# A change to a kernel

A Trainium2 kernel in raw Bass. Each change is traced through the code before it is run; then its result is given, and at the end why.

## The inputs

From the reference program:

~~~python
kernel_name = 'mk_vit_tower_cls_d2_tok_img768_r4_ea8677'
~~~

The reference program's inputs, by name, type and shape:

~~~text
x: float32 [32, 3, 96, 96]
cls_tok: float32 [1, 1, 192]
L0_tok_W: float32 [768, 192]
L0_tok_b: float32 [192]
L0_tok_positions: float32 [1, 192, 14, 14]
L0_tok_cls_embedding: float32 [1, 1, 192]
L0_attn_A_w1: float32 [192, 384]
L0_attn_A_b1: float32 [384]
L0_attn_A_w2: float32 [384, 16]
L0_attn_A_b2: float32 [16]
L0_attn_B_w1: float32 [192, 384]
L0_attn_B_b1: float32 [384]
L0_attn_B_w2: float32 [384, 16]
L0_attn_B_b2: float32 [16]
L0_attn_C_w1: float32 [192, 384]
L0_attn_C_b1: float32 [384]
L0_attn_C_w2: float32 [384, 16]
L0_attn_C_b2: float32 [16]
L0_attn_d_w1: float32 [192, 192]
L0_attn_d_b1: float32 [192]
L0_attn_d_w2: float32 [192, 192]
L0_attn_d_b2: float32 [192]
L0_attn_D_param: float32 [192]
L0_attn_log_dt: float32 [192]
L0_ffn_Wr: float32 [8, 192]
L0_ffn_Wi: float32 [8, 768, 192]
L0_ffn_bi: float32 [8, 768]
L0_ffn_Wo: float32 [8, 192, 768]
L0_ffn_bo: float32 [8, 192]
L1_attn_down_W: float32 [192, 96]
L1_attn_down_b: float32 [96]
L1_attn_up_W: float32 [96, 192]
L1_attn_up_b: float32 [192]
L1_attn_f_in_W: float32 [96, 384]
L1_attn_f_conv_w: float32 [192, 4]
L1_attn_f_conv_b: float32 [192]
L1_attn_f_xproj_W: float32 [192, 56]
L1_attn_f_dt_W: float32 [24, 192]
L1_attn_f_dt_b: float32 [192]
L1_attn_f_A_log: float32 [192, 16]
L1_attn_f_D: float32 [192]
L1_attn_f_out_W: float32 [192, 96]
L1_attn_f_ln_g: float32 [96]
L1_attn_f_ln_b: float32 [96]
L1_attn_b_in_W: float32 [96, 384]
L1_attn_b_conv_w: float32 [192, 4]
L1_attn_b_conv_b: float32 [192]
L1_attn_b_xproj_W: float32 [192, 56]
L1_attn_b_dt_W: float32 [24, 192]
L1_attn_b_dt_b: float32 [192]
L1_attn_b_A_log: float32 [192, 16]
L1_attn_b_D: float32 [192]
L1_attn_b_out_W: float32 [192, 96]
L1_attn_b_ln_g: float32 [96]
L1_attn_b_ln_b: float32 [96]
L1_ffn_router_w: float32 [8, 192]
L1_ffn_router_b: float32 [8]
L1_ffn_expert_w: float32 [8, 192, 192]
L1_ffn_expert_b: float32 [8, 192]
~~~

## The kernel

This version passes the check below. Parts that the changes do not touch are left out, as marked.

~~~python
import numpy as np
import concourse.bass as bass
from concourse import mybir
from contextlib import ExitStack
BATCH, SEQ, D = 32, 38, 192
GROUPS = 4
IMG = BATCH // GROUPS
T = IMG * SEQ
HALF = T // 2
GRID = 6
NP = GRID * GRID
KP, PDIM = 6, 128
# ... lines 13 to 17 left out
QB = 2
MAIN_BLOCKS, FEAT_BLOCKS = DM // FB, D // FB
REST_BLOCKS = FEAT_BLOCKS - MAIN_BLOCKS
QSTEPS = FEAT_BLOCKS // QB
SLOTS, AHEAD, EXPS = 4, 2, 3
# ... lines 23 to 80 left out
    def __init__(self, sem, per_group, start=0):
        self.sem, self.per_group, self.start = sem, per_group, start
    def after(self, g, k):
        return g * self.per_group + (self.start + k)
# ... lines 85 to 88 left out
def vit_tower(nc, x_p, c128a, c64a, c128, c64, ex_m, ex_r, ex_b, out_m, out_r):
    fp32, bf16, i32, u32 = mybir.dt.float32, mybir.dt.bfloat16, mybir.dt.int32, mybir.dt.uint32
    ALU, ACT, AX = mybir.AluOpType, mybir.ActivationFunctionType, mybir.AxisListType
    with ExitStack() as ctx:
# ... lines 93 to 124 left out
        P, M, Q = Stage(), Stage(), Stage()
        L = Stage()
        FW, BW = Stage(), Stage()
# ... lines 128 to 146 left out
        P.V, Q.V = VK[:, 0:T], VK[:, T:2 * T]
# ... lines 148 to 177 left out
        dAK, BBK = (sb(x, [128, SLOTS * QB * T]) for x in ("dA", "BB"))
        aP = sb("aP", [128, 2, 2, PK])
        PRK = sb("PR", [128, 2 * QB * T])
        STK = sb("ST", [128, 2 * QB * T])
# ... lines 182 to 190 left out
        dAq, BBq = (x[:, :].rearrange("p (a b t) -> p a b t", a=SLOTS, b=QB) for x in (dAK, BBK))
        EXq = aP[:, :, :, :].rearrange("p a n k -> p (a n k)")[:, 0:EXPS * QB * T].rearrange("p (a b t) -> p a b t", a=EXPS, b=QB)
        PRq = PRK[:, :].rearrange("p (a b t) -> p a b t", a=2, b=QB)
        PR3 = (PRq[:, 0], PRq[:, 1], VK[:, :].rearrange("p (b t) -> p b t", b=QB))
        STq = STK[:, :].rearrange("p (a b t) -> p a b t", a=2, b=QB)
        BASE = (Q.UP, Q.TM)
        AS = (P.R, Q.R)
        HX = HID[:, :, :].rearrange("p j t -> p (j t)")[:, 0:3 * FT * 128].rearrange("p (b f t) -> p b f t", f=FT, t=128)
        XB, YB = (xp[:, :, :].rearrange("p k t -> p (k t)")[:, j * 3 * D:(j + 1) * 3 * D].rearrange("p (b n) -> p b n", n=D)
                  for j in range(2))
        GA = xp[0:TW, :, :].rearrange("p k t -> p (k t)")[:, 0:2 * TILES * D].rearrange("p (t k n) -> p t k n", k=2, n=D)
        GA0 = BBK[0:TW, 0:2 * TILES * D].rearrange("p (t k n) -> p t k n", k=2, n=D)
        passed = xp[0:TW, :, :].rearrange("p k t -> p (k t)")[:, 6 * D:6 * D + 2 * HALF_BLOCKS * EXPERTS].rearrange("p (a b e) -> p a b e", a=2, e=EXPERTS)
        XTOK = M.ACC
        ZERO = WXR[:, :, :].rearrange("p b n -> p (b n)")[:, 0:PLACES * D // 8]
        LZ = aP[:, 0, 1, :]
        DT24 = aP[0:RANK, 1, 1, 0:T]
        DT24K = aP[:, 1, 1, 0:T]
        FW.URrK, FW.GRrK, BW.URrK, BW.GRrK = P.XrK[:, :], HIDrK[:, :], P.Xm[:, :], HID[:, 2, :]
        for s, src, z, ur, gr in ((FW, Q, ZS[:, :], P.Xr, HIDr),
                                  (BW, P, aP[:, 1, 0, :], P.Xm[0:DR, :], HID[0:DR, 2, :])):
            s.DL, s.UP, s.OM, s.WV, s.TM = src.DL, src.UP, src.OM, src.WV, src.TM
            s.Cw = src.V[:, :]
            s.CV = src.WV[:, :]
            s.YT = src.V[0:BN, :]
            s.ZS, s.URr, s.GRr = z, ur, gr
        DIRS = (FW, BW)
        L.Cm, L.Cr, L.VE, L.RS, L.SQm, L.SQr, L.Xm, L.Xr = P.Cm, P.Cr, P.VE, P.RS, P.SQm, P.SQr, M.Xm, M.Xr
        L.Hm, L.Hr, L.HrK, L.XrK, L.SQrK = P.Hm, P.Hr, P.HrK, M.XrK, P.SQrK
        HBm, HBr = HID[:, 0, :], HID[0:DR, 1, :]
        PS = ctx.enter_context(nc.psum_tensor("PS", [128, 8, 512], fp32))
        Y_BANK = (7, 0)
        MEAN_BANK, ROUTE_BANK = 4, 6
        B1_BANK, C1_BANK = 2, 1
        HIDDEN_ORDER = (9, 10, 0, 1, 2, 3, 4, 5, 6, 7, 8)
        HIDDEN_BANK = 5
        PATCH_BANKS = (HIDDEN_BANK, MEAN_BANK)
        def hidden_bank(g, i):
            return (HIDDEN_BANK, Y_BANK[g % 2])[i % 2]
        X_BANK, Z_BANK, L_BANK, Q_BANK = 1, 5, 5, 6
        AFTER_BANK = Y_BANK
        PSF = PS[:, :, :].rearrange("p b n -> p (b n)")
        BANK = 512
        BW = (PS[:, 2, 0:T], PS[:, 4, BANK - T:BANK])
        BP = (PSF[:, 4 * BANK - QB * T:4 * BANK], PSF[:, 3 * BANK:3 * BANK + QB * T])
        BPq = [x.rearrange("p (b t) -> p b t", b=QB) for x in BP]
        slots_d = nc.dram_tensor("slots_d", [PLACES * 128, D], fp32, kind="Internal").ap()
        outs_d = [nc.dram_tensor(f"outs_d{h}", [HALF_BLOCKS * 128, D], fp32, kind="Internal").ap() for h in range(HALVES)]
        gates_d = nc.dram_tensor("gates_d", [EXPERTS, T], fp32, kind="Internal").ap()
        rows_d = nc.dram_tensor("rows_d", [2, 2, D, T], fp32, kind="Internal").ap()
        h_md = nc.dram_tensor("h_md", [GROUPS, DM, T], fp32, kind="Internal").ap()
        h_rd = nc.dram_tensor("h_rd", [GROUPS, DR, T], fp32, kind="Internal").ap()
        keep_d = nc.dram_tensor("keep_d", [GROUPS, TW, TILES * (2 * EXPERTS + 4)], fp32, kind="Internal").ap()
        s_const = [sem(f"s_const{i}") for i in range(3)]
        s_x, s_tok = sem("s_x"), sem("s_tok")
        turn_taken = sem("turn_taken")
        s_zero = sem("s_zero")
        h_stored, scattered, scatter_free = sig("h_stored", 32), sig("scattered", SCATTERS), sig("scatter_free", 1)
        s_block = [sem(f"s_block{i}") for i in range(3)]
        s_wide = [sem(f"s_wide{i}") for i in range(3)]
        s_narrow = [sem(f"s_narrow{i}") for i in range(3)]
        out_rows = [sem(f"out_rows{i}") for i in range(3)]
        h_loaded, keep_loaded, gathered = sig("h_loaded", 32), sig("keep_loaded", 16), sig("gathered", 16 * 2 * TILES)
        stored, out_free = sig("stored", 32), sig("out_free", 1)
        negA_bounded, prep_pool, prep_act = sem("negA_bounded"), sem("prep_pool"), sem("prep_act")
        blank = sem("blank")
        BLANKS = 18
        def norm_signals(s, n, count):
            s.ln_mean, s.ln_var = sig(n + "_ln_mean", count), sig(n + "_ln_var", count)
            s.ln_centred, s.ln_squares = sig(n + "_ln_centred", 2 * count), sig(n + "_ln_squares", 2 * count)
            s.ln_log, s.ln_rstd, s.ln_x = sig(n + "_ln_log", count), sig(n + "_ln_rstd", count), sig(n + "_ln_x", count)
        def gate_signals(s, n):
            s.logits_mm, s.logits_ready, s.logits_T = sig(n + "_logits_mm", 1), sig(n + "_logits_ready", 1), sig(n + "_logits_T", 1)
            s.gap_ready, s.ratio_ready = sig(n + "_gap_ready", 1), sig(n + "_ratio_ready", 1)
        norm_signals(P, "p", 1)
        norm_signals(M, "m", 1)
        for s, was in ((L, M), (Q, P)):
            s.ln_mean, s.ln_var, s.ln_centred, s.ln_squares = (later(x) for x in (was.ln_mean, was.ln_var, was.ln_centred, was.ln_squares))
            s.ln_log, s.ln_rstd, s.ln_x = later(was.ln_log), later(was.ln_rstd), later(was.ln_x)
        gate_signals(M, "m")
        gate_signals(Q, "q")
        M.acc_started, M.back_T = sig("m_acc_started", 1), sig("m_back_T", 1)
        Q.gates_ready, Q.gates_T, Q.gates_T_ready = (sig("q_" + x, 1) for x in ("gates_ready", "gates_T", "gates_T_ready"))
        P.w_ready, Q.w_ready, base_ready = sig("p_w_ready", 1), sig("q_w_ready", 2), sig("base_ready", 1)
        def both_passes(name, count):
            one = sig(name, count)
# ... lines 277 to 283 stand in the diff
        b_mm, c_mm, c_copied, y_taken = sig("b_mm", 2), sig("c_mm", 2), sig("c_copied", 2), sig("y_taken", 2)
        P.residual, M.residual, Q.residual = sig("p_residual", 1), sig("m_residual", 1), sig("q_residual", 1)
        P.chain, M.chain, Q.chain = sig("p_chain", 1), sig("m_chain", M_CHAIN), sig("q_chain", 19)
        PREP.chain, NORM.chain = sig("prep_chain", 10), sig("norm_chain", 2)
        P.work = P
        hb_copied = sig("hb_copied", 1)
        xtok_mm, xtok_copied = sig("xtok_mm", 2), sig("xtok_copied", 2)
        scan_out = sig("scan_out", 1)
        pair_ready, ranks_mm, slots_ready = sig("pair_ready", 1), sig("ranks_mm", 1), sig("slots_ready", 1)
        table, table_ready = sem("table"), sem("table_ready")
        t_mm, xt_copied, wide_mm, gelu_ready = sig("t_mm", 1), sig("xt_copied", 1), sig("wide_mm", 2), sig("gelu_ready", 2)
        narrow_mm, y_copied = sig("narrow_mm", 1), sig("y_copied", 1)
        rows_ready, rows_chain, mixed = sig("rows_ready", 1), sig("rows_chain", 3), sig("mixed", TILES)
        final = Signal(sem("final"), 1, start=1)
        tok_mm = sig("tok_mm", 2)
        hid_mm, hid_ready = sig("hid_mm", 11), sig("hid_ready", 11)
        a_mm, b1_mm, c1_mm = sig("a_mm", 1), sig("b1_mm", 1), sig("c1_mm", 1)
        a_ready, b1_ready, c1_ready = sig("a_ready", 1), sig("b1_ready", 1), sig("c1_ready", 1)
        delta_mm, delta_ready, packed_x = sig("delta_mm", 1), sig("delta_ready", 1), sig("packed_x", 1)
        ap_ready, c_times_a = sig("ap_ready", QSTEPS), sig("c_times_a", QSTEPS)
        gates_out, gates_in = sig("gates_out", 16), sig("gates_in", 48)
        x_doubled, x_gated, mix_mm, mix_rest_mm = sig("x_doubled", 1), sig("x_gated", MIX_PARTS), sig("mix_mm", 1), sig("mix_rest_mm", 1)
        main_mixed = sig("main_mixed", 1)
        shift_ready, shift_exp = sig("shift_ready", 1), sig("shift_exp", 1)
        bott_mm, bott_ready = sig("bott_mm", 1), sig("bott_ready", 1)
        in_mm, u_ready, taps_ready = sig("in_mm", 4), sig("u_ready", 2), sem("taps_ready")
        dt24_mm, dt24_ready, dt_mm, dt_raw = sig("dt24_mm", 2), sig("dt24_ready", 2), sig("dt_mm", 2), sig("dt_raw", 2)
        exp_dt, log_dt_ready = sig("exp_dt", 2), sig("log_dt_ready", 2)
        y_gated, out_mm, out_copied = sig("y_gated", 2), sig("out_mm", 2), sig("out_copied", 2)
        bn_mean, bn_centred, bn_squares, bn_var = sig("bn_mean", 2), sig("bn_centred", 2), sig("bn_squares", 2), sig("bn_var", 2)
        bn_log, bn_rstd, bn_done = sig("bn_log", 2), sig("bn_rstd", 2), sig("bn_done", 2)
        y_sum, up_proj = sig("y_sum", 1), sig("up_proj", 1)
        block = ctx.enter_context(nc.Block())
        SHARED_BANK = 7
        HALF_FT = FT // 2
        def wide_bank(b, h):
            if b >= HALF_BLOCKS:
                return (0, 4, 3)[(2 * (b - HALF_BLOCKS) + h) % 3]
            return ((5, 5) if b < SCAN_BLOCKS else ((5, 3), (1, 2))[b % 2])[h]
        def seqs(ap):
            return ap.rearrange("p (s t) -> p s t", t=SEQ)
        PARTS = [(slice(0, 128), slice(0, T), slice(0, T), slice(0, DM)),
                 (slice(0, DR), slice(T, PK), slice(0, HALF), slice(DM, D)),
                 (slice(DR, 128), slice(T, PK), slice(HALF, T), slice(DM, D))]
        MAIN_REST = (slice(0, T), slice(T, PK))
        def first_pass(eng, body):
            body(None, 0, None)
            body(0, 1, None)
            for i in range(1, GROUPS - 1):
                body(i, i + 1, i - 1)
            body(GROUPS - 1, None, GROUPS - 2)
            body(None, None, GROUPS - 1)
        def follows(p):
            return None if p is None or p + 1 == GROUPS else p + 1
        def second_pass(eng, part_a, part_b):
            def near(g):
                return g if 0 <= g < GROUPS else None
            part_a(None, None, 0, None)
            part_b(None, None, 0)
            for g in range(GROUPS):
                part_a(g, near(g - 1), near(g + 1), near(g - 2))
                part_b(g, near(g - 1), near(g + 1))
            part_a(None, GROUPS - 1, None, GROUPS - 2)
            part_b(None, GROUPS - 1, None)
            part_a(None, None, None, GROUPS - 1)
        def landings(k, c):
            return k * (QSTEPS // SLOTS) + c // SLOTS + 1
        def block_now(s, p, n):
            if p is not None:
                return None
            return (IN_ROUTE if s is None else IN_SCAN).get(n)
        def is_first(g):
            return isinstance(g, int) and g == 0
        def is_last(g):
            return isinstance(g, int) and g == GROUPS - 1
        @block.sync
        def _(sp):
            sp.dma_start(xp[:, :, :], x_p[0, :, :, :]).then_inc(s_x, 16)
            sp.dma_start(CMA[:, 0:KP * D + DR], c128a[:, 0:KP * D + DR]).then_inc(s_tok, 16)
            sp.dma_start(CMA[:, KP * D + DR:], c128a[:, KP * D + DR:]).then_inc(s_const[0], 16)
# ... lines 364 to 377 left out
            def fill_slot(k, c, slot, signal):
                for kind, ring in enumerate((dAq, BBq)):
                    rows, per, j = rows_d[k, kind, 0:DM, :], MAIN_BLOCKS, c * QB
                    if j >= MAIN_BLOCKS:
                        rows, per, j = rows_d[k, kind, DM:D, :], REST_BLOCKS, j - MAIN_BLOCKS
                    rows = rows.rearrange("(i j) t -> i j t", j=per)[:, j:j + QB, :].rearrange("i j t -> i (j t)")
                    sp.dma_start(ring[:, slot].rearrange("p b t -> p (b t)"),
                                 rows.unsqueeze(0).broadcast_to([NS, FB, QB * T])).then_inc(signal.sem, 16)
            def read_first_rows(s, c):
                if s or c >= SLOTS:
                    sp.wait_ge(P.scanned.sem, P.scanned.after(s, c - SLOTS + 1))
# ... lines 389 to 434 left out
            def load_narrow(expert, p):
                sp.dma_start(WX[:, p, WI:], ex_m[bass.ds(expert, 1), :, WI:].rearrange("e p n -> p (e n)")).then_inc(s_narrow[p], 16)
                sp.dma_start(WXB[:, p, :], ex_b[bass.ds(expert, 1), :, :].rearrange("e p n -> p (e n)").broadcast_to([128, D])).then_inc(s_narrow[p], 16)
# ... lines 438 to 479 left out
            def read_rows(g, k, c):
                n, slot = k * QSTEPS + c, c % SLOTS
                if n >= SLOTS or not is_first(g):
                    sp.wait_ge(q_scanned.sem, q_scanned.after(g, n - SLOTS + 1))
                fill_slot(k, c, slot, landed[slot])
# ... lines 485 to 487 left out
            def read_gates(g):
                sp.wait_ge(gates_out.sem, gates_out.after(g, 16))
                sp.dma_start(GX[:, 0:EXPERTS, :].rearrange("p e t -> p (e t)"),
                             gates_d.rearrange("e t -> (e t)").unsqueeze(0).broadcast_to([128, EXPERTS * T])).then_inc(gates_in.sem, 16)
                for h in range(2):
                    every = gates_d.rearrange("(e h) t -> h e t", h=2)[h:h + 1, :, :]
                    sp.dma_start(GX[h * DR:(h + 1) * DR, EXPERTS:, :], every.broadcast_to([DR, EXPERTS // 2, T])).then_inc(gates_in.sem, 16)
# ... lines 495 to 533 left out
        def _(pool):
# ... lines 535 to 542 left out
            def decay_step(s, c):
                slot = c % SLOTS
                pool.wait_ge(P.landed[slot].sem, P.landed[slot].after(s, 32 * landings(0, c)))
                pool.wait_ge(P.decay_ready.sem, P.decay_ready.after(s, c + 1))
                now, before = dAq[:, slot].rearrange("p b t -> p (b t)"), EXq[:, c % EXPS].rearrange("p b t -> p (b t)")
                nc.gpsimd.tensor_tensor(now[:, 1:], now[:, 1:], before[:, 0:QB * T - 1], ALU.mult).then_inc(ap_ready.sem, 1)
            def first_product(s, c):
                pool.wait_ge(c_times_a.sem, c_times_a.after(s, c + 1))
                pool.wait_ge(P.scanned.sem, P.scanned.after(s, c + 1))
                nc.gpsimd.tensor_tensor(PR3[c % 3], PR3[c % 3], STq[:, c % 2], ALU.mult).then_inc(P.product.sem, 1)
# ... lines 553 to 614 left out
            def product_step(g, k, c):
                n = k * QSTEPS + c
                pool.wait_ge(q_scanned.sem, q_scanned.after(g, n + 1))
# ... lines 618 to 621 left out
                nc.gpsimd.tensor_tensor(PRq[:, c % 2], STq[:, c % 2], DIRS[k].Cw.unsqueeze(1).broadcast_to([128, QB, T]),
                                        ALU.mult).then_inc(q_product.sem, 1)
            def gate_inputs(g, part):
# ... lines 625 to 627 left out
                nc.gpsimd.tensor_tensor(GX[:, 2 * part:2 * part + 2, :], GX[:, 2 * part:2 * part + 2, :],
                                        x[:, :].unsqueeze(1).broadcast_to([128, 2, T]), ALU.mult).then_inc(x_gated.sem, 1)
# ... lines 630 to 658 left out
        def _(act):
# ... lines 660 to 762 left out
            def q_decay(g, k, c):
                slot = c % SLOTS
                act.wait_ge(landed[slot].sem, landed[slot].after(g, 32 * landings(k, c)))
                for i in range(QB):
                    j = k * FEAT_BLOCKS + c * QB + i
                    ln_and_exp()
                    last = nc.scalar.activation(dAq[:, slot, i, :], dAq[:, slot, i, :], ACT.Exp, scale=negA[:, j:j + 1])
                last.then_inc(decay_ready.sem, 1)
# ... lines 771 to 777 left out
            def p_decay(g, c):
# ... lines 779 to 783 left out
                for i in range(QB):
                    j = c * QB + i
                    ln_and_exp()
                    last = nc.scalar.activation(EXq[:, c % EXPS, i, :], AS[g % 2][:, :], ACT.Exp, scale=neg_dtq[:, j:j + 1])
                last.then_inc(P.decay_ready.sem, 1)
# ... lines 789 to 816 left out
            def first(s, p, m):
                for n in range(QSTEPS):
# ... lines 819 to 855 left out
                    if n == 11 and p is not None:
# ... lines 857 to 859 left out
                        nc.scalar.activation(PS[:, B1_BANK, 0:T], PS[:, B1_BANK, 0:T], ACT.Identity, bias=cm("m2_b", 1, 2)).then_inc(b1_ready.sem, 1)
# ... lines 861 to 942 left out
        def _(dve):
# ... lines 944 to 952 left out
            dve.wait_ge(prep_act, 3)
            nc.vector.tensor_scalar(negA[:, :], negA[:, :], -1.0, -A_MIN, ALU.mult, ALU.min).then_inc(prep_act, 1)
            links = {}
            def link(s, g, ins):
                links[s] += 1
                ins.then_inc(s.chain.sem, 1)
                dve.wait_ge(s.chain.sem, s.chain.after(g, links[s]))
            def centre(s, src, g, li, bank):
                dve.wait_ge(s.ln_mean.sem, s.ln_mean.after(g, li + 1))
                nc.vector.tensor_tensor(s.Cm[:, :], src.Hm[:, :], PS[:, bank, 0:T], ALU.subtract).then_inc(s.ln_centred.sem, 1)
                nc.vector.tensor_tensor(s.Cr[:, :], src.Hr[:, :], PS[0:DR, bank, 0:T], ALU.subtract).then_inc(s.ln_centred.sem, 1)
            def scale(s, g, li):
                dve.wait_ge(s.ln_rstd.sem, s.ln_rstd.after(g, li + 1))
                nc.vector.tensor_tensor(s.Xm[:, :], s.Cm[:, :], s.RS[:, :], ALU.mult)
                nc.vector.tensor_tensor(s.Xr[:, :], s.Cr[:, :], s.RS[0:DR, :], ALU.mult).then_inc(s.ln_x.sem, 1)
            def gate_views(s):
                L, q, oh1, oh2, L2, w = [s.gate[0:TW, j] for j in range(6)]
                if s is M:
                    oh1, oh2 = KEEP[:, :, 0:EXPERTS], KEEP[:, :, EXPERTS:2 * EXPERTS]
                return [L, q, oh1, oh2, L2, w], [s.gs[0:TW, j] for j in range(8)]
            def over(ap):
                return ap.unsqueeze(2).broadcast_to([TW, TILES, EXPERTS])
            def gates_top(s, g, bank):
                (L, q, oh1, oh2, L2, w), (m1, m2, gap, ratio, den, inv, w2, rk) = gate_views(s)
                rank = cm("rank", p=TW).unsqueeze(1).broadcast_to([TW, TILES, EXPERTS])
                dve.wait_ge(s.logits_T.sem, s.logits_T.after(g, 1))
                link(s, g, nc.vector.tensor_copy(L, PS[0:TW, bank, 0:TILES * EXPERTS].rearrange("p (t e) -> p t e", e=EXPERTS)))
                def pick(src, m, oh):
                    link(s, g, nc.vector.tensor_reduce(m, src, AX.X, ALU.max))
                    link(s, g, nc.vector.tensor_tensor(q, src, over(m), ALU.is_equal))
                    link(s, g, nc.vector.tensor_tensor(q, q, rank, ALU.mult))
                    link(s, g, nc.vector.tensor_reduce(rk, q, AX.X, ALU.max))
                    link(s, g, nc.vector.tensor_tensor(oh, q, over(rk), ALU.is_equal))
                pick(L, m1, oh1)
                link(s, g, nc.vector.scalar_tensor_tensor(L2, oh1, -3.0e38, L, ALU.mult, ALU.add))
                pick(L2, m2, oh2)
                nc.vector.tensor_tensor(gap, m2, m1, ALU.subtract).then_inc(s.gap_ready.sem, 1)
                if s is M:
                    nc.vector.tensor_tensor(w, oh1, oh2, ALU.add).then_inc(pair_ready.sem, 1)
                if s is Q:
                    nc.vector.tensor_tensor(s.gate[0:TW, 6], L, over(m1), ALU.subtract).then_inc(shift_ready.sem, 1)
            def gates_weights(s, g):
                (L, q, oh1, oh2, L2, w), (m1, m2, gap, ratio, den, inv, w2, rk) = gate_views(s)
                dve.wait_ge(s.ratio_ready.sem, s.ratio_ready.after(g, 1))
                link(s, g, nc.vector.tensor_scalar(den, ratio, 1.0, None, ALU.add))
                dve.wait_ge(shift_exp.sem, shift_exp.after(g, 1))
                link(s, g, nc.vector.tensor_reduce(rk, s.gate[0:TW, 7], AX.X, ALU.add))
                link(s, g, nc.vector.scalar_tensor_tensor(den, rk, 1e-9, den, ALU.mult, ALU.add))
                link(s, g, nc.vector.reciprocal(inv, den))
                link(s, g, nc.vector.tensor_tensor(w2, ratio, inv, ALU.mult))
                link(s, g, nc.vector.tensor_tensor(oh1, oh1, over(inv), ALU.mult))
                link(s, g, nc.vector.tensor_tensor(oh2, oh2, over(w2), ALU.mult))
                nc.vector.tensor_tensor(w, oh1, oh2, ALU.add).then_inc(s.gates_ready.sem, 1)
            def route(g):
                (L, q, oh1, oh2, pos, pair), (m1, m2, gap, ratio, den, inv, w2, rk) = gate_views(M)
                kw1, kw2 = (KEEP[:, :, 2 * EXPERTS + j] for j in range(2))
                dve.wait_ge(M.ratio_ready.sem, M.ratio_ready.after(g, 1))
                link(M, g, nc.vector.tensor_scalar(den, ratio, 1.0, None, ALU.add))
                link(M, g, nc.vector.reciprocal(kw1, den))
                nc.vector.tensor_tensor(kw2, ratio, kw1, ALU.mult)
            def give_slots(g):
                (L, q, oh1, oh2, pos, pair), _ = gate_views(M)
                slot1, slot2 = (KEEP[:, :, 2 * EXPERTS + j] for j in (2, 3))
                dve.wait_ge(ranks_mm.sem, ranks_mm.after(g, 1))
                link(M, g, nc.vector.tensor_tensor(pos, PS[0:TW, ROUTE_BANK, 0:TILES * EXPERTS].rearrange("p (t e) -> p t e", e=EXPERTS),
                                                   run[:, :].unsqueeze(1).broadcast_to([TW, TILES, EXPERTS]), ALU.add))
                nc.vector.tensor_tensor(run[:, :], run[:, :], PS[0:TW, ROUTE_BANK, TILES * EXPERTS:(TILES + 1) * EXPERTS], ALU.add)
                nc.vector.tensor_tensor(q, oh1, pos, ALU.mult)
                link(M, g, nc.vector.tensor_tensor(L, oh2, pos, ALU.mult))
                nc.vector.tensor_reduce(slot1, q, AX.X, ALU.add)
                link(M, g, nc.vector.tensor_reduce(slot2, L, AX.X, ALU.add))
                nc.vector.tensor_copy(slot_u[:, :, :], KEEP[:, :, 2 * EXPERTS + 2:2 * EXPERTS + 4]).then_inc(slots_ready.sem, 1)
            def gates_rows(s, g, bank):
                dve.wait_ge(s.gates_T.sem, s.gates_T.after(g, 1))
                nc.vector.tensor_copy(s.LW, PS[0:EXPERTS, bank, 0:T]).then_inc(s.gates_T_ready.sem, 1)
            def flat(ap, back):
                ap = ap.rearrange("p n t -> p (n t)")
                return ap[:, ::-1] if back else ap
            def first_b_product(g, c):
                slot = c % SLOTS
# ... lines 1033 to 1042 stand in the diff
                    first_b_product(g, c)
                else:
                    dve.wait_ge(c1_ready.sem, c1_ready.after(g, 1))
                dve.wait_ge(P.decay_ready.sem, P.decay_ready.after(g, c + 1))
                if g or c >= 3:
                    dve.wait_ge(P.summed.sem, P.summed.after(g, c - 2))
                nc.vector.tensor_tensor(PR3[c % 3], EXq[:, c % EXPS], PS[:, C1_BANK, 0:T].unsqueeze(1).broadcast_to([128, QB, T]),
# ... lines 1050 to 1078 stand in the diff
                for k in range(2):
                    Hs, rows, pos, cls, bank = ((P.Hm, 128, posb_m, "cls_m", PATCH_BANKS[0]), (P.Hr, DR, posb_r, "cls_r", PATCH_BANKS[1]))[k]
                    hv = seqs(Hs[:, :])
                    nc.vector.tensor_copy(hv[:, :, 0:2], cm(cls, p=rows).unsqueeze(1).broadcast_to([rows, IMG, 2]))
                    dve.wait_ge(tok_mm.sem, tok_mm.after(g, k + 1))
                    last = nc.vector.tensor_tensor(hv[:, :, 2:SEQ],
                                                   PS[0:rows, bank, 0:IMG * NP].rearrange("p (b t) -> p b t", t=NP),
                                                   pos[:, :].unsqueeze(1).broadcast_to([rows, IMG, NP]), ALU.add)
                last.then_inc(P.residual.sem, 1)
                dve.wait_ge(P.residual.sem, P.residual.after(g, 1))
            def first_scan_input(g):
                dve.wait_ge(delta_ready.sem, delta_ready.after(g, 1))
                dve.wait_ge(packed_x.sem, packed_x.after(g, 1))
                link(P, g, nc.vector.tensor_scalar(P.OM[:, :], P.DL[:, :], -1.0, 1.0, ALU.mult, ALU.add))
                for h, cols in enumerate(MAIN_REST):
                    nc.vector.scalar_tensor_tensor(P.WV[:, cols], P.OM[:, cols], dt0[:, h:h + 1], P.UP[:, cols], ALU.mult, ALU.mult)
                nc.vector.memset(seqs(P.DL[:, :])[:, :, 0:1], 0.0).then_inc(P.w_ready.sem, 1)
                for rows, cols, toks, feats in PARTS:
                    x, h, D0 = (P.Xm, P.Hm, cm("D0", 0, 1)) if feats.start == 0 else (P.Xr, P.Hr, cm("D0", 1, 2, p=DR))
                    last = nc.vector.scalar_tensor_tensor(BASE[g % 2][rows, cols], x[:, toks], D0, h[:, toks], ALU.mult, ALU.add)
                last.then_inc(base_ready.sem, 1)
            def first_scan_output(g, before):
                if before >= 0:
                    dve.wait_ge(h_stored.sem, h_stored.after(before, 32))
                    dve.wait_ge(M.ln_centred.sem, M.ln_centred.after(before, 2))
                dve.wait_ge(base_ready.sem, base_ready.after(g, 1))
                dve.wait_ge(P.summed.sem, P.summed.after(g, QSTEPS))
                for rows, cols, toks, feats in PARTS:
                    h = M.Hm if feats.start == 0 else M.Hr
                    last = nc.vector.tensor_tensor(h[:, toks], BASE[g % 2][rows, cols], PS[rows, Y_BANK[g % 2], cols], ALU.add)
                last.then_inc(scan_out.sem, 1)
                dve.wait_ge(scan_out.sem, scan_out.after(g, 1))
            def steps(g, k):
                s = DIRS[k]
                links[PREP] = 5 * k
                dve.wait_ge(dt_raw.sem, dt_raw.after(g, k + 1))
                dve.wait_ge(exp_dt.sem, exp_dt.after(g, k + 1))
                link(PREP, g, nc.vector.tensor_scalar(s.TM[:, :], s.OM[:, :], 1.0, -1.0, ALU.add, ALU.add))
                dve.wait_ge(log_dt_ready.sem, log_dt_ready.after(g, k + 1))
                link(PREP, g, nc.vector.tensor_tensor(s.OM[:, :], s.OM[:, :], s.TM[:, :], ALU.subtract))
                link(PREP, g, nc.vector.tensor_tensor(s.OM[:, :], s.OM[:, :], LZ, ALU.add))
                link(PREP, g, nc.vector.scalar_tensor_tensor(s.DL[:, :], s.DL[:, :], 0.0, s.OM[:, :], ALU.max, ALU.add))
                link(PREP, g, nc.vector.tensor_tensor(s.WV[:, :], s.DL[:, :], s.UP[:, :], ALU.mult))
                assert links[PREP] == 5 * k + 5, links[PREP]
                first = slice(SEQ - 1, SEQ) if k == 1 else slice(0, 1)
                nc.vector.memset(seqs(s.DL[:, :])[:, :, first], RESTART).then_inc(Q.w_ready.sem, 1)
            def gated_output(g, k):
                d, s = "fb"[k], DIRS[k]
                dve.wait_ge(q_summed.sem, q_summed.after(g, (k + 1) * QSTEPS))
                for h, cols in enumerate(MAIN_REST):
                    last = nc.vector.scalar_tensor_tensor(s.TM[:, cols], s.UP[:, cols], cm(d + "Dp", h, h + 1), PS[:, Y_BANK[k], cols], ALU.mult, ALU.add)
                last.then_inc(y_taken.sem, 1)
                dve.wait_ge(y_taken.sem, y_taken.after(g, k + 1))
                nc.vector.tensor_tensor(s.CV[:, 0:T], s.TM[:, 0:T], s.ZS[:, 0:T], ALU.mult)
                nc.vector.tensor_tensor(s.GRr[:, 0:HALF], s.TM[0:DR, T:PK], s.ZS[0:DR, T:PK], ALU.mult)
                nc.vector.tensor_tensor(s.GRr[:, HALF:T], s.TM[DR:128, T:PK], s.ZS[DR:128, T:PK], ALU.mult).then_inc(y_gated.sem, 1)
            def output_centre(g, k):
                dve.wait_ge(out_copied.sem, out_copied.after(g, k + 1))
                dve.wait_ge(bn_mean.sem, bn_mean.after(g, k + 1))
                nc.vector.tensor_tensor(Q.Cm[0:BN, :], DIRS[k].YT, PS[0:BN, AFTER_BANK[k], 0:T], ALU.subtract).then_inc(bn_centred.sem, 1)
            def output_norm(g, k):
                d = "fb"[k]
                links[NORM] = k
                dve.wait_ge(bn_rstd.sem, bn_rstd.after(g, k + 1))
                link(NORM, g, nc.vector.tensor_tensor(Q.Cm[0:BN, :], Q.Cm[0:BN, :], Q.RS[0:BN, :], ALU.mult))
                nc.vector.tensor_scalar(YS[:, k, :], Q.Cm[0:BN, :], cm(d + "lng", 0, 1, p=BN), cm(d + "lng", 1, 2, p=BN),
                                        ALU.mult, ALU.add).then_inc(bn_done.sem, 1)
            def first(s, p, m):
                links[M], links[P] = 0, 0
                for n in range(QSTEPS):
                    if s is not None:
                        first_step(s, n)
                    if n == 0 and s is None and p is not None:
                        tokens(p)
                        centre(P, P, p, 0, MEAN_BANK)
                    if n == 1:
                        if p is not None:
                            scale(P, p, 0)
                        if m is not None:
                            first_scan_output(m, m - 1)
# ... lines 1159 to 1177 left out
                    if s is None and m == GROUPS - 1 and n == 0:
                        dve.wait_ge(s_const[2], 32)
                        for d in "fb":
                            taps = cm(d + "taps", p=BN).rearrange("p (s n) -> p s n", n=PAD)
                            last = nc.vector.tensor_tensor(taps, taps, cm(d + "in_x", p=BN).unsqueeze(1).broadcast_to([BN, 4, PAD]), ALU.mult)
# ... lines 1183 to 1192 left out
            done = [1]
            def then(ins):
                done[0] += 1
                ins.then_inc(table, 1)
                dve.wait_ge(table, done[0])
# ... lines 1198 to 1200 left out
            def make_table(h):
                dve.wait_ge(slots_ready.sem, slots_ready.after(PER_HALF * (h + 1), 0))
                then(nc.vector.tensor_tensor(used, run[:, :], cm("eoff", h * EXPERTS, (h + 1) * EXPERTS, p=TW), ALU.subtract))
                then(nc.vector.tensor_tensor(steps80[:, :, :], used.unsqueeze(2).broadcast_to([TW, EXPERTS, EXPERTS]),
                                             cm("blk", p=TW).unsqueeze(1).broadcast_to([TW, EXPERTS, EXPERTS]), ALU.is_gt))
                then(nc.vector.tensor_reduce(blocks, steps80[:, :, :], AX.X, ALU.add))
                then(nc.vector.tensor_tensor(steps80[:, :, :], blocks.unsqueeze(1).broadcast_to([TW, EXPERTS, EXPERTS]),
                                             cm("below", p=TW).rearrange("p (a b) -> p a b", b=EXPERTS), ALU.mult))
                then(nc.vector.tensor_reduce(start, steps80[:, :, :], AX.X, ALU.add))
                to = h * EXPERTS
                nc.vector.scalar_tensor_tensor(deltas[h], start, 128.0, cm("eoff", to, to + EXPERTS, p=TW), ALU.mult, ALU.subtract)
# ... lines 1212 to 1214 left out
                then(nc.vector.tensor_tensor(passed[:, 0], which.unsqueeze(2).broadcast_to([TW, HALF_BLOCKS, EXPERTS]),
                                             end.unsqueeze(1).broadcast_to([TW, HALF_BLOCKS, EXPERTS]), ALU.is_ge))
                nc.vector.tensor_reduce(expert, passed[:, 0], AX.X, ALU.add)
                then(nc.vector.tensor_tensor(passed[:, 1], passed[:, 0], blocks.unsqueeze(1).broadcast_to([TW, HALF_BLOCKS, EXPERTS]), ALU.mult))
                then(nc.vector.tensor_reduce(before, passed[:, 1], AX.X, ALU.add))
                then(nc.vector.scalar_tensor_tensor(place, expert, float(HALF_CAP), which, ALU.mult, ALU.add))
# ... lines 1221 to 1251 left out
            def find_rows(g):
# ... lines 1253 to 1255 left out
                db = deltas[g // PER_HALF].unsqueeze(1).broadcast_to([TW, TILES, EXPERTS])
                nc.vector.tensor_tensor(q, oh1, db, ALU.mult)
                rows_link(g, nc.vector.tensor_tensor(L, oh2, db, ALU.mult))
# ... lines 1259 to 1262 left out
            def combine(g):
                dve.wait_ge(gathered.sem, gathered.after(g, 16 * 2 * TILES))
                rows = GA if g else GA0
                for t in range(TILES):
                    last = nc.vector.tensor_scalar(M.ACC[0:TW, t, :], rows[:, t, 0, :], KEEP[:, t, 2 * EXPERTS:2 * EXPERTS + 1], None, ALU.mult)
                last.then_inc(M.acc_started.sem, 1)
                dve.wait_ge(M.acc_started.sem, M.acc_started.after(g, 1))
                for t in range(TILES):
                    nc.vector.scalar_tensor_tensor(M.ACC[0:TW, t, :], rows[:, t, 1, :], KEEP[:, t, 2 * EXPERTS + 1:2 * EXPERTS + 2],
                                                   M.ACC[0:TW, t, :], ALU.mult, ALU.add).then_inc(mixed.sem, 1)
# ... lines 1273 to 1360 left out
        def _(pe):
# ... lines 1362 to 1402 left out
            def back(s, g, bank_m, bank_r):
# ... lines 1404 to 1437 left out
            def project_states(g, k):
# ... lines 1439 to 1441 left out
                if not is_first(g):
                    pe.wait_ge(q_scanned.sem, q_scanned.after(g - 1, (k + 1) * QSTEPS))
                by_state(d + "xb", s, BW[k]).then_inc(b_mm.sem, 1)
# ... lines 1445 to 1459 left out
            def add_states(bank, c, products):
                for i in range(QB):
                    j, x = c * QB + i, products[:, i, :]
# ... lines 1463 to 1531 left out
            def bank_free(b, h):
# ... lines 1533 to 1538 left out
                elif b == SCAN_BLOCKS:
                    if h == 0:
                        pe.wait_ge(c_times_a.sem, c_times_a.after(GROUPS, 0))
                    else:
                        pe.wait_ge(P.scanned.sem, P.scanned.after(GROUPS, 0))
# ... lines 1544 to 1593 left out
            def first(s, p, m):
# ... lines 1595 to 1600 left out
                for n in range(QSTEPS):
# ... lines 1602 to 1649 left out
                    if n == 11 and p is not None:
                        if s is not None:
                            pe.wait_ge(P.scanned.sem, P.scanned.after(s, QSTEPS))
                        states(p, 1, B1_BANK).then_inc(b1_mm.sem, 1)
# ... lines 1654 to 1679 left out
            def part_a(g, tail, nxt, mix):
                for n in range(QSTEPS):
# ... lines 1682 to 1715 left out
                    if nxt is not None:
                        if n == 9:
# ... lines 1718 to 1726 left out
                            back(M, nxt, L_BANK, X_BANK)
# ... lines 1728 to 1798 left out
def _arrays(inp):
    I = {k: np.asarray(v) for k, v in inp.items()}
# ... lines 1801 to 1834 left out
    put("log_dtq", _by_state_and_feature(np.broadcast_to(I["L0_attn_log_dt"][:, None], (D, NS))))
# ... lines 1836 to 1846 left out
    put("rank", np.broadcast_to(np.arange(EXPERTS, 0, -1, dtype=np.float32), (128, EXPERTS)))
# ... lines 1848 to 1850 left out
    put("eoff", np.broadcast_to(np.concatenate([first, upper]), (128, 2 * EXPERTS)))
    put("blk", np.broadcast_to(np.arange(EXPERTS, dtype=np.float32) * 128, (128, EXPERTS)))
    e = np.arange(EXPERTS)
    put("below", np.broadcast_to((e[None, :] < e[:, None]).astype(np.float32).reshape(1, -1), (128, EXPERTS * EXPERTS)))
    put("bid", np.broadcast_to(np.arange(HALF_BLOCKS, dtype=np.float32), (128, HALF_BLOCKS)))
# ... lines 1856 to 1868 left out
    for d in "fb":
# ... lines 1870 to 1874 left out
        put(d + "taps", np.broadcast_to(taps, (BN, 4 * PAD)))
# ... lines 1876 to 1908 left out
~~~

## The check

Each version is built for the chip and then run in the instruction-level simulator with its race detector on. The run must end, and the outputs must be finite and agree with the reference within bounds. A version can fail by a data race, a semaphore race, a deadlock, NaN or inf, wrong values, a read of memory that it has not written, or a refusal by the build. The simulator fills memory that was never written with NaN and refuses most reads of bytes that still belong to an earlier tile.

## Change 1, to the kernel above

~~~diff
--- before.py
+++ after.py
@@ -277,7 +277,8 @@
             return one, Signal(one.sem, 2 * count, GROUPS * count)
         P.rows_written, rows_written = both_passes("rows_written", 96)
         P.landed, landed = zip(*(both_passes(f"landed{i}", 32 * QSTEPS // SLOTS) for i in range(SLOTS)))
-        (P.b_times_w, b_times_w), (P.decay_ready, decay_ready) = (both_passes(x, QSTEPS) for x in ("b_times_w", "decay_ready"))
+        (P.b_times_w, b_times_w), (P.decay_ready, decay_ready) = (both_passes(x, n) for x, n in (("b_times_w", QB * QSTEPS), ("decay_ready", QSTEPS)))
+        first_half, q_half = both_passes("q_half", QSTEPS)
         P.scanned, q_scanned = both_passes("q_scanned", QSTEPS)
         P.product, q_product = both_passes("q_product", QSTEPS)
         P.summed, q_summed = both_passes("q_summed", QSTEPS)
@@ -1033,10 +1034,11 @@
                 if c == 0:
                     dve.wait_ge(b1_ready.sem, b1_ready.after(g, 1))
                 dve.wait_ge(P.landed[slot].sem, P.landed[slot].after(g, 32 * landings(0, c)))
-                if c or g:
-                    dve.wait_ge(P.scanned.sem, P.scanned.after(g, c))
-                nc.vector.tensor_tensor(BPq[0], BBq[:, slot], PS[:, B1_BANK, 0:T].unsqueeze(1).broadcast_to([128, QB, T]),
-                                        ALU.mult).then_inc(P.b_times_w.sem, 1)
+                for i in range(QB):
+                    if c or g:
+                        done = (first_half, P.scanned)[i]
+                        dve.wait_ge(done.sem, done.after(g, c))
+                    nc.vector.tensor_tensor(BPq[0][:, i], BBq[:, slot, i], PS[:, B1_BANK, 0:T], ALU.mult).then_inc(P.b_times_w.sem, 1)
             def first_step(g, c):
                 slot = c % SLOTS
                 if c:
@@ -1050,29 +1052,36 @@
                                         ALU.mult).then_inc(c_times_a.sem, 1)
                 if c == 0:
                     first_b_product(g, 0)
-                dve.wait_ge(P.b_times_w.sem, P.b_times_w.after(g, c + 1))
+                dve.wait_ge(P.b_times_w.sem, P.b_times_w.after(g, QB * c + 1))
                 dve.wait_ge(ap_ready.sem, ap_ready.after(g, c + 1))
                 if g or c >= 2:
                     dve.wait_ge(P.product.sem, P.product.after(g, c - 1))
-                nc.vector.tensor_tensor_scan(flat(STq[:, c % 2], False), flat(dAq[:, slot], False),
-                                             BP[0], 0.0, ALU.mult, ALU.add).then_inc(P.scanned.sem, 1)
+                nc.vector.tensor_tensor_scan(STq[:, c % 2, 0], dAq[:, slot, 0], BPq[0][:, 0], 0.0, ALU.mult, ALU.add).then_inc(first_half.sem, 1)
+                dve.wait_ge(P.b_times_w.sem, P.b_times_w.after(g, QB * (c + 1)))
+                nc.vector.tensor_tensor_scan(STq[:, c % 2, 1], dAq[:, slot, 1], BPq[0][:, 1], 0.0, ALU.mult, ALU.add).then_inc(P.scanned.sem, 1)
             def b_product(g, k, c):
                 slot = c % SLOTS
                 if c == 0:
                     dve.wait_ge(b_mm.sem, b_mm.after(g, k + 1))
                 dve.wait_ge(landed[slot].sem, landed[slot].after(g, 32 * landings(k, c)))
-                dve.wait_ge(q_scanned.sem, q_scanned.after(g, k * QSTEPS + c))
-                nc.vector.tensor_tensor(BPq[k], BBq[:, slot], BW[k].unsqueeze(1).broadcast_to([128, QB, T]),
-                                        ALU.mult).then_inc(b_times_w.sem, 1)
+                for i in range(QB):
+                    done = (q_half, q_scanned)[i if c else 1]
+                    dve.wait_ge(done.sem, done.after(g, k * QSTEPS + c))
+                    nc.vector.tensor_tensor(BPq[k][:, i], BBq[:, slot, i], BW[k], ALU.mult).then_inc(b_times_w.sem, 1)
             def direction_step(g, k, c):
                 n, slot, back = k * QSTEPS + c, c % SLOTS, k == 1
                 b_product(g, k, c)
-                dve.wait_ge(b_times_w.sem, b_times_w.after(g, n + 1))
+                dve.wait_ge(b_times_w.sem, b_times_w.after(g, QB * n + 1))
                 dve.wait_ge(decay_ready.sem, decay_ready.after(g, n + 1))
                 if n >= 2 or not is_first(g):
                     dve.wait_ge(q_product.sem, q_product.after(g, n - 1))
-                nc.vector.tensor_tensor_scan(flat(STq[:, c % 2], back), flat(dAq[:, slot], back),
-                                             BP[k][:, ::-1] if back else BP[k], 0.0, ALU.mult, ALU.add).then_inc(q_scanned.sem, 1)
+                def ordered(ap):
+                    return ap[:, ::-1] if back else ap
+                nc.vector.tensor_tensor_scan(ordered(STq[:, c % 2, 0]), ordered(dAq[:, slot, 0]), ordered(BPq[k][:, 0]),
+                                             0.0, ALU.mult, ALU.add).then_inc(q_half.sem, 1)
+                dve.wait_ge(b_times_w.sem, b_times_w.after(g, QB * (n + 1)))
+                nc.vector.tensor_tensor_scan(ordered(STq[:, c % 2, 1]), ordered(dAq[:, slot, 1]), ordered(BPq[k][:, 1]),
+                                             0.0, ALU.mult, ALU.add).then_inc(q_scanned.sem, 1)
             def tokens(g):
                 if g:
                     dve.wait_ge(base_ready.sem, base_ready.after(g - 1, 1))
~~~

### Trace

1. The hunks, in the diff's order.
 - Signals: `b_times_w` goes from `QSTEPS` to `QB * QSTEPS` per group and `decay_ready` keeps `QSTEPS`. A new semaphore `q_half` has the views `first_half` and `q_half`.
 - `first_b_product`: one [128, 2, T] multiply into `BPq[0]` becomes two [128, T] multiplies. The waits are `first_half` for i=0 and `P.scanned` for i=1.
 - `first_step`: one flat scan becomes two; half 0 increments `first_half` and half 1 increments `P.scanned`.
 - `b_product`: the same split for `BPq[k]`, with `q_half` or `q_scanned` as the wait.
 - `direction_step`: two scans, each reversed for k=1.

2. Numbers. T = 8*38 = 304, so QB*T = 608. `n == 11` sits in a `range(QSTEPS)` loop, and 12 is taken for QSTEPS. `BP[0]` is PSF columns 1440..2047: half 0 is 1440..1743 (bank 2 columns 416..511 and bank 3 columns 0..207), half 1 is 1744..2047 (bank 3). `BP[1]` is 1536..2143: half 0 is 1536..1839 (bank 3), half 1 is 1840..2143 (bank 3 from 304, bank 4 up to 95). The halves of one k are disjoint.

3. Signal arithmetic. `both_passes` returns `Signal(one.sem, 2 * count, GROUPS * count)` as its second view. `b_times_w` has 24 per group in pass one, 96 in total. The second view starts at 96 with 48 per group. Increments are 2 per step over 12 steps in pass one and over 24 steps in pass two, which match. `first_half` gets 12 per group and 48 in total; `q_half` starts at 48 with 24 per group, and one increment per `direction_step` gives 24. The generator yields two pairs, so the unpacking fits. Printed declarations come to roughly 150 semaphores, so one more likely fits in the 256 on the core, of which some are reserved.

4. Does any other wait still count `b_times_w` in whole steps? The printed waits are in `first_step` (`QB * c + 1`, `QB * (c + 1)`) and `direction_step` (`QB * n + 1`, `QB * (n + 1)`), all converted. SP, PE and Pool wait on `scanned` or `q_scanned` in the printed lines. Left-out lines cannot be checked.

5. First pass, g=0, c=0. No wait on scans is made; the two multiplies raise `b_times_w` to 1 and 2. The wait for 1 releases scan half 0, whose input was written by the first increment. The wait for 2 releases half 1. Each read after write on VectorE has its own wait on `b_times_w`; the Trainium skill's VectorE page says that the DRAIN does not make such a read safe.

6. c=1. i=0 waits `first_half.after(0, 1)` = 1, so scan half 0 of c=0 has finished reading 1440..1743. Scan half 1 may still be reading 1744..2047, which is disjoint. i=1 waits `P.scanned` = 1. c=11 waits for 11 on each. At g=1, c=0 the condition `if c or g` is true and both wait for 12. All of these values are raised by earlier instructions in the same queue, so no cycle arises.

7. Could the multiply of half 0 overlapping scan half 1 in bank 3 be a bank collision? The PSUM page states the collision for two different engines, and both instructions here are VectorE's, whose queue is strict FIFO. The bytes do not meet either.

8. Second pass, k=0, g=0, c=0: index `i if c else 1` gives 1, so both halves wait `q_scanned.after(0, 0)` = 48, the end of pass one. At k=1, c=0 both wait 48+12 = 60. This matters: `BPq[1][:, 0]` (1536..1839) overlaps both halves of `BPq[0]`, and a wait on `q_half` alone would have left 1744..1839 open to the last k=0 scan. The `if c else 1` selection covers it. From k=1 of g to k=0 of g+1 both halves likewise wait `q_scanned`, at 48+24(g+1). At k=1, c=5, i=0 waits `q_half` = 48+24g+17, the half 0 scan of c=4.

9. Does a flat scan carry state across the blocks, which the split would lose? In pass one `memset(seqs(P.DL[:, :])[:, :, 0:1], 0.0)` puts 0 at every sequence start. `decay_step` multiplies that by an exponential, so the decay at flat index 304 is 0, and index 0 is unmultiplied and 0. State restarts at the block edge, and the initial 0.0 gives the same value. In pass two `RESTART` is placed at each sequence start, or at `SEQ - 1` for k=1. Its value is left out, but it already had to cut the sequences within a block; a fresh 0.0 is exactly the state such a cut aims for.

10. Backward order. Formerly the flat reversal ran block 1 and then block 0; now block 0 is reversed and then block 1 is reversed. Output, decay and input are all reversed inside their own block, so element t still meets element t. The blocks are independent by step 9, so values stand.

11. Consumers of half 0. Of the scan signals, Pool's `product_step` waits only `q_scanned.after(g, n + 1)`, raised by half 1. Is half 0 of `STq` certain to be written? The skill gives VectorE as strict FIFO, and half 0 precedes half 1 there. Does the detector accept that? `scale` writes `s.Xm` without an increment and signals only on `s.Xr`, so one increment on the later instruction already covers an earlier one in the passing version.

12. Overwriting `STq[:, c % 2]`: the wait on `P.product.after(g, c - 1)` or `q_product.after(g, n - 1)` still stands before half 0, and half 1 follows in order. For c=2 it waits for the product of c=0, the last reader of that slot.

13. Slot refills. SP waits `P.scanned.after(s, c - SLOTS + 1)` or its q form. Half 1's scan comes after the wait for both multiplies and after half 0's scan, so its increment shows that both reads of `BBq` and both of `dAq` have gone by. This covers every read of the refilled slot.

14. PE against banks 2 and 4. `states(p, 1, B1_BANK)` waits `P.scanned.after(s, QSTEPS)`, and `project_states` waits `q_scanned.after(g - 1, (k + 1) * QSTEPS)`; both count half 1. The PSUM reads of `BW[k]` happen before those scans. `BW[1]` in bank 4 is columns 208..511, clear of `BP[1]`, which ends at 95.

15. Legality. `tensor_tensor` takes `BBq` in SBUF and `PS` in PSUM, a single PSUM tensor input, with an fp32 PSUM output. The scan takes `dAq` from SBUF and `BPq` from PSUM and writes SBUF. All shapes are [128, 304], all starts are partition 0, so the different-quadrant hang cannot arise. The `[:, ::-1]` slice was already taken on 2-D views. `done` and `i` are local to their functions, so the outer `done = [1]` is untouched.

16. Weighing: no fault follows from the printed lines. The riskiest access is the early write of `BPq[k][:, 0]` while the previous half 1 scan runs. Disjoint columns plus the wait on `q_half`/`first_half` close it, and `[i if c else 1]` closes the change of direction. The remaining risk is an omitted line that uses the old `b_times_w` count. The forecast is a pass.

Verdict before the run: it passes the check (chance of passing: 90 in 100).

### Result

The version passed the check. It also gave the right result on a Trainium2 chip.

## Why change 1 passed

A near version failed with a data race:

~~~text
RaceCondition: Single-core race (core 0)
WRITE(PS) without proper synchronization with prior op READ(PS) which is DVE instruction #677, but this WRITE is only synchronized with DVE instructions through #676.
Prior Instruction I-6143 : DVE TensorScalarPtr wait:S[b_times_w]>=120 out=[dt.float32@ST_set+912:[[1216, 128], [1, 304]]] in=[dt.float32@dA_set+2128:[[2432, 128], [1, 304]], 0, dt.float32@PS_set+1744:[[4096, 128], [1, 304]]] op0=AluOpType.mult reverse0=False op1=AluOpType.add reverse1=False apply_transpose=False is_tensor_scalar_addr=False is_scalar_tensor_tensor=True is_tensor_tensor_scan=True negate_second_output=False  update:S[q_scanned]++1
[cut]
~~~

From that version to this one:

~~~diff
--- before.py
+++ after.py
@@ -1066,5 +1066,5 @@
                 dve.wait_ge(landed[slot].sem, landed[slot].after(g, 32 * landings(k, c)))
                 for i in range(QB):
-                    done = (q_half, q_scanned)[i]
+                    done = (q_half, q_scanned)[i if c else 1]
                     dve.wait_ge(done.sem, done.after(g, k * QSTEPS + c))
                     nc.vector.tensor_tensor(BPq[k][:, i], BBq[:, slot, i], BW[k], ALU.mult).then_inc(b_times_w.sem, 1)
~~~

The weakest point is the change of direction, from `k=0` to `k=1`. `BPq[0][:, 1]` covers `PS` columns 1744 to 2047 and `BPq[1][:, 0]` covers 1536 to 1839, so they share 1744 to 1839. An increment of `q_half` proves that a half 0 scan is over, but not the half 1 scan that follows it. The line `done = (q_half, q_scanned)[i if c else 1]` makes both multiplies of `c == 0` wait on `q_scanned`, which the half 1 scan raises.

The near version used `[i]`. Its message names the unfinished reader: a scan waiting `b_times_w` >= 120, reading `PS_set+1744` and updating `q_scanned`. For g=0, 96 + 2*(n+1) = 120 gives n=11, the last step of `k=0`. The write was ordered only through #676, likely the half 0 scan, because `q_half` at 48+12=60 was met. The message does not print the writing instruction; likely it is the i=0 multiply at `k=1, c=0`.

The code gives the column overlap and the message the missing order. For c above 0, half i is overwritten only after its own scan, and the halves of one `k` are disjoint. Whether the near version would go wrong on a chip: not run.

The trace in hindsight. The forecast was right. Step 8 decided it: it named 1744..1839 as left open by a wait on `q_half` alone, and the near version's message shows that read at 1744. Its values 48, 60 and 48+24g+17 recount correctly. Step 2 took 12 for `QSTEPS` from `n == 11`; the 120 in the message agrees with it. Step 9 rested on the omitted value of `RESTART`, and step 4 on omitted waits for `b_times_w`; the pass and the right chip result leave no sign of trouble in either. Step 11's doubt, whether one increment on half 1 covers half 0 for Pool, is settled for the checker by the pass.

To carry over. When one operation is split into halves with separate completion semaphores, compare the address ranges wherever the buffer base changes. Where a new half overlaps both old halves, its write must wait for the last reader of both.
